# A change to a kernel

A Trainium2 kernel in raw Bass. Each change is traced through the code before it is run; then its result is given, and at the end why.

## The inputs

The reference program's inputs, by name, type and shape:

~~~text
L0_attn_x: float32 [4, 1024, 256]
L0_attn_norm1_w: float32 [256]
L0_attn_Wx: float32 [256, 256]
L0_attn_Wy: float32 [256, 256]
L0_attn_conv_w: float32 [4, 256]
L0_attn_conv_b: float32 [256]
L0_attn_Wi: float32 [256, 256]
L0_attn_Wa: float32 [256, 256]
L0_attn_lam: float32 [256]
L0_attn_Wo: float32 [256, 256]
L0_attn_norm2_w: float32 [256]
L0_attn_Wg: float32 [256, 1024]
L0_attn_Wu: float32 [256, 1024]
L0_attn_Wd: float32 [1024, 256]
L0_ffn_W1: float32 [256, 1024]
L0_ffn_b1: float32 [1024]
L0_ffn_W2: float32 [1024, 256]
L0_ffn_b2: float32 [256]
~~~

## The kernel

This version passes the check below. Parts that the changes do not touch are left out, as marked.

~~~python
from contextlib import ExitStack
import concourse.bass as bass
from concourse import mybir
FP32 = mybir.dt.float32
FP32R = mybir.dt.float32r
ACT = mybir.ActivationFunctionType
ALU = mybir.AluOpType
P = 128
T = 512
TT = T // P
TAPS = 4
LOOKBACK = TAPS - 1
# ... lines 13 to 19 left out
DMA = 16
def griffin_mlp_kernel(nc, x, norm1_w, Wx, Wy, conv_w, conv_b, Wi, Wa, lam, Wo, norm2_w, Wg, Wu, Wd,
                       W1, b1, W2, b2, out):
    B, S, D = x.shape
    H = Wg.shape[1]
    KD = D // P
    KH = H // P
    PAIRS = TT // 2
    CHUNKS = B * S // T
# ... lines 29 to 33 left out
    with ctx:
# ... lines 35 to 39 left out
        w_hi, w_lo = {}, {}
        for n, w in dram.items():
            w_hi[n] = sb(f"w_{n}_hi", [P, w.shape[0] // P, w.shape[1]], FP32R)
            w_lo[n] = sb(f"w_{n}_lo", [P, w.shape[0] // P, w.shape[1]], FP32R)
        WIDTH = KD * H
        raw_of = {}
        with nc.sbuf_tensor("first_tT", [P, 2, KD, T], FP32) as raw:
            first_tT = [raw[:, c, :, :] for c in range(2)]
        with nc.sbuf_tensor("raw_2", [P, WIDTH], FP32) as raw:
            raw_of["2"] = raw[:, :]
# ... lines 50 to 53 left out
        with nc.sbuf_tensor("raw_xyai", [P, 4, KD * D], FP32) as raw:
            for at, n in enumerate("xyai"):
                raw_of[n] = raw[:, at, :]
# ... lines 57 to 62 left out
        with nc.sbuf_tensor("raw_o", [P, KD * D], FP32) as raw:
            raw_of["o"] = raw[:, :]
        h1.append(sb("h1_1", [P, TT, D]))
        with nc.sbuf_tensor("raw_1", [P, WIDTH], FP32) as raw:
            raw_of["1"] = raw[:, :]
        rows = [sb(f"row{i}", [P, TT, D]) for i in range(2)]
        normed = sb("normed", [P, TT, D])
# ... lines 70 to 74 left out
        with nc.sbuf_tensor("raw_gud", [P, 3, WIDTH], FP32) as raw:
            for at, n in enumerate("gud"):
                raw_of[n] = raw[:, at, :]
# ... lines 78 to 83 left out
        VECS = {"n1": 0, "cb": 2, "lam": 4, "n2": 6, "cw": 8, "b1": 16}
# ... lines 85 to 103 left out
        GATE, UP, DOWN, SECOND, MIX = 0, 1, 2, 4, 6
        def vec(name, m):
            return vecs[:, VECS[name] + m:VECS[name] + m + 1]
        pieces = {"x": 2, "y": 2, "a": 1, "i": 1, "o": 1, "g": 2, "u": 2, "d": 2, "1": 2, "2": 2}
        def piece(ap, n, k):
            width = KD * dram[n].shape[1] * (dram[n].shape[0] // D) // pieces[n]
            return ap[:, k * width:(k + 1) * width]
        def flat(tensor):
            return tensor[:, :, :].rearrange("p k n -> p (k n)")
        def pair_of(tile, q):
            return tile[:, 2 * q:2 * q + 2, :].rearrange("p t d -> p (t d)")
        def gate_bank(r):
            return psum[SECOND] if r in (1, 3, 5) else psum[GATE]
# ... lines 117 to 132 left out
        def step_bank(i):
            return psum[(GATE, UP, MIX, MIX + 1)[i % 4]][:, 0:T // 2]
# ... lines 135 to 138 left out
        w_loaded = {n: sem(f"w_{n}_loaded") for n in dram}
        hi_split = {n: sem(f"w_{n}_hi_split") for n in dram}
        lo_split = {n: sem(f"w_{n}_lo_split") for n in dram}
# ... lines 142 to 150 left out
        x0_loaded = [sem(f"x0_loaded{q}") for q in range(PAIRS)]
# ... lines 152 to 171 left out
        tanh_a_ready = sem("tanh_a_ready")
# ... lines 173 to 189 left out
        rms2_rstd = sem("rms2_rstd")
        u_ready = sem("u_ready")
        xh_ready = sem("xh_ready")
        uT_done = sem("uT_done")
# ... lines 194 to 227 left out
        def _(sync):
            def load_x(c):
                sync.dma_start(xs[c % 2][:, :, :],
                               x_dram[c:c + 1, :, :, :].rearrange("c p t d -> (c p) t d")
                               ).then_inc(x_loaded[c % 2], DMA)
            def load_first_x(q):
                sync.dma_start(xs[0][:, 2 * q:2 * q + 2, :],
                               x_dram[0:1, :, 2 * q:2 * q + 2, :].rearrange("c p t d -> (c p) t d")
                               ).then_inc(x0_loaded[q], DMA)
            def load_w(n):
                kt = dram[n].shape[0] // P
                sync.dma_start(raw_of[n].rearrange("p (k n) -> p k n", k=kt),
                               dram[n].rearrange("(k p) n -> p k n", p=P)).then_inc(w_loaded[n], DMA)
            def store_out(c):
                for q in range(PAIRS):
                    sync.wait_ge(out_ready, 4 * c + 2 * q + 2)
                    at = c * PAIRS + q
                    sync.dma_start(out_dram[at:at + 1, :, :, :].rearrange("c p t d -> (c p) t d"),
                                   rows[c % 2][:, 2 * q:2 * q + 2, :]).then_inc(out_stored[c % 2], DMA)
            for q in range(PAIRS):
                load_first_x(q)
            for src, name, n in ((norm1_w, "n1", KD), (conv_b, "cb", KD), (lam, "lam", KD),
                                 (norm2_w, "n2", KD), (b1, "b1", KH)):
                sync.dma_start(vec_rows[VECS[name]:VECS[name] + n, :],
                               src.rearrange("(k p) -> k p", p=P)).then_inc(vecs_loaded, DMA)
            sync.dma_start(vec_rows[VECS["cw"]:VECS["cw"] + TAPS * KD, :],
                           conv_w.rearrange("t (k p) -> (t k) p", p=P)).then_inc(vecs_loaded, DMA)
# ... lines 255 to 259 left out
            sync.dma_start(b2_rows[:, :], b2.partition_broadcast(P)).then_inc(b2_loaded, DMA)
# ... lines 261 to 270 left out
            for tiles in (slice(0, 2), slice(2, 3), slice(3, 4)):
                sync.wait_ge(out_ready, TT * LAST + tiles.stop)
                at = LAST * PAIRS + tiles.start // 2
                cols = slice(tiles.start % 2, (tiles.stop - 1) % 2 + 1)
                sync.dma_start(out_dram[at:at + 1, :, cols, :].rearrange("c p t d -> (c p) t d"),
                               rows[LAST % 2][:, tiles, :]).then_inc(out_stored[LAST % 2], DMA)
            for i in range(2):
                sync.wait_ge(out_stored[i], (CHUNKS // 2 * PAIRS + i) * DMA)
        @block.tensor
        def _(pe):
            def product_step(dst, n, m, k, hi, lo):
                cols = slice(m * P, (m + 1) * P)
                nc.tensor.matmul(dst, w_hi[n][:, k, cols], hi[:, k, :], start=(k == 0), stop=False)
                nc.tensor.matmul(dst, w_hi[n][:, k, cols], lo[:, k, :], start=False, stop=False)
# ... lines 285 to 289 left out
            def product_by_tokens(dst, n, k, hi, lo, start, stop):
                nc.tensor.matmul(dst, hi, w_hi[n][:, k, :], start=start, stop=False, skip_group_check=True)
                nc.tensor.matmul(dst, hi, w_lo[n][:, k, :], start=False, stop=False, skip_group_check=True)
                return nc.tensor.matmul(dst, lo, w_hi[n][:, k, :], start=False, stop=stop, skip_group_check=True)
# ... lines 294 to 299 left out
            def transposed_by_pairs(src, c, ready, done, bank, fillers):
                for q in range(PAIRS):
                    pe.wait_ge(ready, 4 * c + 2 * q + 2)
                    for tt in (2 * q, 2 * q + 1):
                        for f in range(KD):
                            last = nc.tensor.transpose(pair_bank(bank, q)[:, f, (tt % 2) * P:(tt % 2 + 1) * P],
                                                       src[:, tt, f * P:(f + 1) * P], ident[:, :])
                    last.then_inc(done, 1)
                    keep_running(fillers[q], SECOND)
# ... lines 309 to 312 left out
            def split_done(*names):
                for n in names:
                    pe.wait_ge(hi_split[n], pieces[n])
                    pe.wait_ge(lo_split[n], pieces[n])
            def transpose_t(c):
                pe.wait_ge(uT_lo_ready, 2 * c)
                pe.wait_ge(t_ready, 4 * c + 4)
                transposed(normed, tT_done)
            def raw_weight(n):
                return raw_of[n].rearrange("p (k n) -> p k n", k=KD)
# ... lines 323 to 340 left out
            def first_out(bank):
                for q in range(PAIRS):
# ... lines 343 to 362 left out
            def mix_input(c, bank=MIX):
                for m in range(KD):
                    if bank == MIX:
                        pe.wait_ge(tanh_a_ready, 2 * c + m + 1)
# ... lines 367 to 380 left out
            def transpose_u(c):
                pe.wait_ge(u_ready, 4 * c + 4)
                transposed(normed, uT_done)
# ... lines 384 to 421 left out
            def step_up(i):
# ... lines 423 to 432 left out
                for k in range(KD):
                    nc.tensor.matmul(step_bank(i), w_hi["1"][:, k, cols], x1T_hi[:, k, half(q)], start=(k == 0),
                                     stop=False)
                    nc.tensor.matmul(step_bank(i), w_hi["1"][:, k, cols], x1T_lo[:, k, half(q)], start=False,
# ... lines 437 to 440 left out
            def step_tile(i, tt):
                m = i % KH
                at = step_cols(i).start + tt % 2 * P
                first = m == 0 and (tt % 2 == 0 or tt == TT - 1)
                return product_by_tokens(last_sum(tt), "2", m, hid_hi[:, i % SLOTS, at:at + P],
                                         hid_lo[:, i % SLOTS, at:at + P], first, m == KH - 1)
# ... lines 447 to 455 left out
            def last_second():
# ... lines 457 to 459 left out
                for q in range(PAIRS):
# ... lines 461 to 490 left out
                elif r < UNITS + 2:
                    pe.wait_ge(gelu_ready, UNITS)
                    pe.wait_ge(gu_ready, UNITS)
                    pe.wait_ge(hid_hi_ready, UNITS - LAG_UP)
                else:
                    pe.wait_ge(hid_hi_ready, w - 1)
                product(mlp_bank(w)[:, :], "1", m, x1T_hi, x1T_lo).then_inc(w1_done, 1)
            def mlp_down(w):
                c, m = divmod(w, KH)
                pe.wait_ge(hid_lo_ready, w + 1)
                if m == 0 and c >= 1:
                    pe.wait_ge(s2_ready, 2 * c)
                for tt in range(TT):
                    last = product_by_tokens(half_bank(SECOND, tt), "2", m, hid_hi[:, w % SLOTS, toks(tt)],
                                             hid_lo[:, w % SLOTS, toks(tt)], m == 0 and tt % 2 == 0, m == KH - 1)
                last.then_inc(e_done, 1)
            def units(r):
                return 0 <= r < UNITS
            def first_period(r):
                gate_up(r)
                if r == 1:
                    pe.wait_ge(hi_split["d"], pieces["d"])
                    pe.wait_ge(lo_split["d"], 1)
                if r == 5:
                    pe.wait_ge(lo_split["d"], pieces["d"])
                if 1 <= r < KH - 1:
                    down(r - 1)
                if r == 3:
                    split_done("a", "i")
                    mix_decay(1)
                    mix_input(1)
                if r == 6:
                    pe.wait_ge(t_ready, 12)
                    transposed(normed, tT_done, bank=SECOND)
                if r == KH - 1:
                    split_done("o")
                    mix_out(1)
                    down(r - 1)
                    down(r)
                    split_done("x")
                    mix_x(2, [0])
                    transposed_by_pairs(normed, 1, u_ready, uT_done, SECOND, (0, 0))
                    mix_x(2, [1])
            def round_of(r):
                p, m = divmod(r, KH)
                n = p + 1
# ... lines 537 to 567 left out
            def keep_running(times, bank):
                for _ in range(times):
                    nc.tensor.matmul(psum[bank][:, 0:P], ident[:, :], ident[:, :], start=True, stop=True)
            pe.wait_ge(ident_ready, 1)
            keep_running(8, SECOND)
            pe.wait_ge(vecs_loaded, 6 * DMA)
            nc.tensor.transpose(psum[UP][:, 0:NV], vec_rows[:, :], ident[0:NV, 0:NV]).then_inc(vecs_transposed, 1)
            keep_running(1, SECOND)
            transposed_by_pairs(normed, 0, t_ready, tT_done, MIX, (2, 3))
            pe.wait_ge(w_loaded["x"], DMA)
            first_x(0)
            keep_running(7, SECOND)
            pe.wait_ge(vecs_ready, 1)
            pe.wait_ge(w_loaded["a"], DMA)
            first_decay(GATE)
            pe.wait_ge(w_loaded["i"], DMA)
            raw_product(SECOND, "i", xb, wi_done)
            pe.wait_ge(tap_done, 2)
            pe.wait_ge(t_ready, 8)
            transposed(normed, tT_done)
# ... lines 588 to 601 stand in the diff
                round_of(r)
            down(UNITS - 1)
            last_second()
        @block.scalar
        def _(act):
            def square_first_x():
                for q in range(PAIRS):
                    act.wait_ge(x0_loaded[q], DMA)
                    for tt in (2 * q, 2 * q + 1):
                        last = nc.scalar.activation(flat(decay)[:, tt * D:(tt + 1) * D], xs[0][:, tt, :], ACT.Square,
                                                    accum_out=ss1[:, tt:tt + 1])
                    last.then_inc(x_squared, 1)
            def square_x(c):
                act.wait_ge(x_loaded[c % 2], (c // 2 + c % 2) * DMA)
                act.wait_ge(rms1_ms, x_squares(c - 1))
                if c >= 2:
                    act.wait_ge(h_ready, 2 if c == 2 else 2 * c)
                for tt in range(TT):
                    last = nc.scalar.activation(flat(decay)[:, tt * D:(tt + 1) * D], xs[c % 2][:, tt, :], ACT.Square,
                                                accum_out=ss1[:, tt:tt + 1])
                last.then_inc(x_squared, 1)
            def third_norm_t():
                act.wait_ge(uT_done, 2)
                act.wait_ge(rms1_rstd, x_squares(2))
                for tt in range(TT):
                    nc.scalar.activation(normed[:, tt, :], xs[0][:, tt, :], ACT.Copy,
# ... lines 628 to 632 left out
            def split_hi_by_pairs(dst, c, bank, done, ready):
                for q in range(PAIRS):
                    act.wait_ge(done, 2 * c + q + 1)
                    nc.scalar.activation(dst[:, :, half(q)], pair_bank(bank, q), ACT.Copy).then_inc(ready, 1)
            def conv_start(c, m):
# ... lines 638 to 642 left out
                nc.scalar.activation(xb[:, m, :], psum[MIX + m][:, :], ACT.Identity, bias=vec("cb", m),
                                     scale=vec("cw", LOOKBACK * KD + m)).then_inc(tap_done, 1)
# ... lines 645 to 648 left out
            def tanh_decay(c, bank=MIX):
                act.wait_ge(x_squared, x_squares(2 if c == 1 else max(c, 1)))
                for m in range(KD):
                    act.wait_ge(wa_done, 2 * c + m + 1)
                    nc.scalar.activation(decay[:, m, :], psum[bank + m][:, :], ACT.Tanh,
                                         scale=0.5).then_inc(tanh_a_ready, 1)
# ... lines 655 to 661 left out
            def exp_decay(c):
                for m in range(KD):
                    act.wait_ge(tanh_a_ready, 2 * c + m + 1)
                    nc.scalar.activation(decay[:, m, :], decay[:, m, :], ACT.Exp, bias=half_c[:, m:m + 1],
# ... lines 666 to 680 left out
            def gelu_y(c, bank=MIX):
                if c == 1:
                    act.wait_ge(wo_done, PAIRS)
# ... lines 684 to 689 left out
            def square_h1(c):
                act.wait_ge(rms2_ms, h1_squares(c - 1))
                for tt in range(TT):
                    act.wait_ge(h1_ready, 2 * c + tt // 2 + 1)
                    last = nc.scalar.activation(flat(inp)[:, tt * D:(tt + 1) * D], h1[c % 2][:, tt, :], ACT.Square,
                                                accum_out=ss2[:, tt:tt + 1])
                last.then_inc(h1_squared, 1)
            def square_first_h1(c):
                if c:
                    act.wait_ge(rms2_ms, h1_squares(c - 1))
                for q in range(PAIRS):
                    act.wait_ge(h1_ready, 2 * c + q + 1)
                    for tt in (2 * q, 2 * q + 1):
                        last = nc.scalar.activation(flat(inp)[:, tt * D:(tt + 1) * D], h1[c][:, tt, :], ACT.Square,
                                                    accum_out=ss2[:, tt:tt + 1])
                    last.then_inc(h1_squared, 1)
            def first_norm_u(c):
                act.wait_ge(tT_done, 4 + 2 * c)
                for q in range(PAIRS):
                    act.wait_ge(rms2_rstd, 2 * c + q + 1)
                    for tt in (2 * q, 2 * q + 1):
                        nc.scalar.activation(normed[:, tt, :], h1[c][:, tt, :], ACT.Copy,
                                             scale=rstd2[:, tt:tt + 1]).then_inc(u_ready, 1)
# ... lines 713 to 718 left out
            def relu(w):
# ... lines 720 to 724 left out
                nc.scalar.activation(hid_raw[:, w % SLOTS, :], bank[:, :], ACT.Relu,
                                     bias=vec("b1", m)).then_inc(relu_ready, 1)
                if w >= SLOTS:
                    act.wait_ge(e_done, w - SLOTS + 1)
                nc.scalar.activation(hid_hi[:, w % SLOTS, :], bank[:, :], ACT.Relu,
                                     bias=vec("b1", m)).then_inc(hid_hi_ready, 1)
            def step_relu(i):
# ... lines 732 to 736 left out
                nc.scalar.activation(hid_raw[:, i % SLOTS, step_cols(i)], step_bank(i), ACT.Relu,
                                     bias=vec("b1", i % KH)).then_inc(step_relu_ready, 1)
# ... lines 739 to 742 left out
                nc.scalar.activation(hid_hi[:, i % SLOTS, step_cols(i)], step_bank(i), ACT.Relu,
                                     bias=vec("b1", i % KH)).then_inc(step_hi_ready, 1)
            def weight_hi(n, norm=None, ks=None):
                act.wait_ge(w_loaded[n], DMA)
                for k in range(pieces[n]) if ks is None else ks:
                    dst, src = piece(flat(w_hi[n]), n, k), piece(raw_of[n], n, k)
                    if norm:
                        ins = nc.scalar.activation(dst, src, ACT.Copy, scale=vec(norm, k))
                    else:
                        ins = nc.scalar.activation(dst, src, ACT.Copy)
                    ins.then_inc(hi_split[n], 1)
            def units(r):
                return 0 <= r < UNITS
            def first_period(r):
                n = 1
                gelu_gate(r)
                if r == 0:
                    weight_hi("a")
                    weight_hi("i")
                    weight_hi("1", ks=[0])
                if r == 1:
                    weight_hi("1", ks=[1])
                    weight_hi("o")
                    xb_hi(n, [0])
                    weight_hi("2", ks=[0])
                    xb_hi(n, [1])
# ... lines 769 to 777 stand in the diff
                    square_decay(n)
                    act.preload_act_table(ACT.Gelu_apprx_tanh)
                if r == 4:
                    gate_scale(n)
                    act.preload_act_table(ACT.Gelu_apprx_tanh)
                if r == 5:
                    third_norm_t()
                if r == 6:
                    hy_hi(n)
                if r == 7:
                    act.wait_ge(lo_split["2"], pieces["2"])
                    split_hi(tT_hi, tT_done, tT_hi_ready, 2, bank=SECOND)
                    square_first_h1(n)
                    first_norm_u(n)
                    split_hi_by_pairs(uT_hi, n, SECOND, uT_done, uT_hi_ready)
            def round_of(r):
                p, m = divmod(r, KH)
# ... lines 795 to 818 left out
                if mixing:
                    if m == 7:
                        split_hi(uT_hi, uT_done, uT_hi_ready, n)
                if units(r - LAG_UP):
                    relu(r - LAG_UP)
                if mixing:
                    if m == 0:
                        conv_start(n, 0)
                    if m == 4:
                        gate_scale(n)
                        act.preload_act_table(ACT.Gelu_apprx_tanh)
                    if m == 6 and n + 1 < CHUNKS:
                        square_x(n + 1)
            square_first_x()
            act.wait_ge(vecs_transposed, 1)
            nc.scalar.activation(vecs[:, :], psum[UP][:, 0:NV], ACT.Copy).then_inc(vecs_ready, 1)
            act.wait_ge(vecs_ready, 1)
            nc.scalar.activation(sp[:, 0, :], vecs[:, VECS["lam"]:VECS["lam"] + KD], ACT.Abs).then_inc(lam_abs, 1)
            act.wait_ge(lam_abs, 1)
            nc.scalar.activation(sp[:, 1, :], sp[:, 0, :], ACT.Exp, scale=-1.0).then_inc(lam_exp, 1)
            act.wait_ge(tT_done, 1)
            for f in range(KD):
                nc.scalar.activation(first_tT[0][:, f, half(0)], pair_bank(MIX, 0)[:, f, :], ACT.Copy,
                                     scale=vec("n1", f)).then_inc(first_tT_ready, 1)
# ... lines 843 to 849 stand in the diff
            tanh_input(0, bank=SECOND)
# ... lines 851 to 865 stand in the diff
            for r in range(KH, UNITS):
                round_of(r)
            for w in (UNITS - KH - 2, UNITS - KH - 1):
                relu(w)
            for q in range(PAIRS):
                act.wait_ge(x1T_done, 2 * LAST + q + 1)
                nc.scalar.activation(x1T_hi[:, :, half(q)], pair_bank(MIX, q), ACT.Copy).then_inc(x1T_hi_ready, 1)
            for i in range(STEPS):
                step_relu(i)
        @block.vector
        def _(dve):
            def split_lo(dst, hi, hi_ready, ready, c, bank=MIX):
                for f in range(KD):
                    dve.wait_ge(hi_ready, 2 * c + f + 1)
                    nc.vector.tensor_tensor(dst[:, f, :], psum[bank + f][:, :], hi[:, f, :].bitcast(FP32),
                                            ALU.subtract).then_inc(ready, 1)
            def split_lo_by_pairs(dst, hi, c, bank, hi_ready, ready):
                for q in range(PAIRS):
# ... lines 884 to 886 left out
            def first_norm_t():
                for q in range(PAIRS):
                    dve.wait_ge(rms1_rstd, q + 1)
                    for tt in (2 * q, 2 * q + 1):
                        nc.vector.tensor_scalar(normed[:, tt, :], xs[0][:, tt, :], rstd1[:, tt:tt + 1], None,
                                                ALU.mult).then_inc(t_ready, 1)
            def squared_decay():
                dve.wait_ge(xtail_saved, 1)
                for m in range(KD):
                    dve.wait_ge(a_ready, m + 1)
                    nc.vector.tensor_tensor(xv[:, m, 0:T], decay[:, m, :], decay[:, m, :],
                                            ALU.mult).then_inc(a_squared, 1)
                    room(0, [m])
            def convolve_half(c, step, m):
                tap = LOOKBACK - 1 - step
                if step == 0:
                    dve.wait_ge(xhead_ready, c + 1)
                    dve.wait_ge(xraw_ready, 2 * c + m + 1)
                    dve.wait_ge(tap_done, 2 * c + m + 1)
                else:
                    dve.wait_ge(taps_added, taps_done(c, step - 1, m))
                nc.vector.scalar_tensor_tensor(
                    xb[:, m, :], xv[:, m, tap:tap + T], vec("cw", tap * KD + m), xb[:, m, :],
                    ALU.mult, ALU.add).then_inc(taps_added, 1)
            def convolve(c, step):
                for m in range(KD):
                    convolve_half(c, step, m)
# ... lines 914 to 923 left out
            def gated_input(c, ms=range(KD)):
                for m in ms:
                    dve.wait_ge(tanh_i_ready, 2 * c + m + 1)
                    nc.vector.scalar_tensor_tensor(inp[:, m, :], inp[:, m, :], 1.0, xb[:, m, :], ALU.add,
                                                   ALU.mult).then_inc(ix_ready, 1)
            def scan_input(c, m):
                dve.wait_ge(gate_ready, 2 * c + m + 1)
                dve.wait_ge(ix_ready, 2 * c + m + 1)
                nc.vector.tensor_tensor(inp[:, m, :], inp[:, m, :], xv[:, m, 0:T], ALU.mult).then_inc(b_ready, 1)
            def scan(c, m):
# ... lines 934 to 937 left out
                nc.vector.tensor_tensor_scan(xv[:, m, 0:T], decay[:, m, :], inp[:, m, :],
                                             0.0 if begins else h_last[:, m:m + 1],
                                             ALU.mult, ALU.add).then_inc(h_ready, 1)
            def gated(c, ms=range(KD)):
                for m in ms:
# ... lines 943 to 945 left out
                    nc.vector.tensor_tensor(gy[:, m, :], gy[:, m, :], xv[:, m, 0:T],
                                            ALU.mult).then_inc(hy_ready, 1)
# ... lines 948 to 952 left out
            def add_mix(c, q, bank=MIX):
                dve.wait_ge(wo_done, 2 * c + q + 1)
                nc.vector.tensor_tensor(pair_of(h1[c % 2], q), psum[bank + q][:, :], pair_of(xs[c % 2], q),
                                        ALU.add).then_inc(h1_ready, 1)
# ... lines 957 to 967 left out
            def normalise(c, i, q, ready):
                row = rows[c % 2]
                dve.wait_ge(ln_rstd_ready[i], 2 * c + q + 1)
                for tt in (2 * q, 2 * q + 1):
                    nc.vector.tensor_scalar(row[:, tt, :], row[:, tt, :], ln_mv[i][:, tt, 0:1],
                                            ln_rstd[i][:, tt:tt + 1], ALU.subtract, ALU.mult).then_inc(ready, 1)
            def first_sum(c):
                dve.wait_ge(d_done, 8 * c + 8)
                dve.wait_ge(xh_ready, 2 * c + 2)
                if c >= 2:
                    dve.wait_ge(out_stored[c % 2], c // 2 * PAIRS * DMA)
                for q in range(PAIRS):
                    nc.vector.tensor_tensor(pair_of(rows[c % 2], q), psum[DOWN + q][:, :], pair_of(h1[c % 2], q),
                                            ALU.add).then_inc(s1_ready, 1)
            def second_sum(c):
                dve.wait_ge(e_done, 8 * c + 8)
                dve.wait_ge(b2_added, 4 * c + 4)
                for q in range(PAIRS):
                    total = pair_of(rows[c % 2], q)
                    nc.vector.tensor_tensor(total, psum[SECOND + q][:, :], total,
                                            ALU.add).then_inc(s2_ready, 1)
            def gate_times_up(r):
                dve.wait_ge(gelu_ready, r + 1)
                dve.wait_ge(up_done, r + 1)
                nc.vector.tensor_tensor(gu_raw[:, r % SLOTS, :], up_bank(r)[:, :], gu_raw[:, r % SLOTS, :],
                                        ALU.mult).then_inc(gu_ready, 1)
# ... lines 994 to 1006 left out
            def last_tile_sum(tt):
                total = rows[LAST % 2][:, tt, :]
                dve.wait_ge(tile_e_done, tt - 1)
                nc.vector.tensor_tensor(total, last_sum(tt), total, ALU.add).then_inc(s2_ready, 1)
# ... lines 1011 to 1014 left out
            def last_tile_norm(tt):
                total = rows[LAST % 2][:, tt, :]
                dve.wait_ge(ln_rstd_ready[1], 2 * LAST + tt)
                nc.vector.tensor_scalar(total, total, ln_mv[1][:, tt, 0:1], ln_rstd[1][:, tt:tt + 1],
                                        ALU.subtract, ALU.mult).then_inc(out_ready, 1)
            def weight_lo(n, norm=None, ks=None):
                for k in range(pieces[n]) if ks is None else ks:
                    dve.wait_ge(hi_split[n], k + 1)
                    dst, src = piece(flat(w_lo[n]), n, k), piece(raw_of[n], n, k)
                    hi = piece(flat(w_hi[n]), n, k).bitcast(FP32)
                    if norm:
                        ins = nc.vector.scalar_tensor_tensor(dst, src, vec(norm, k), hi, ALU.mult, ALU.subtract)
                    else:
                        ins = nc.vector.tensor_tensor(dst, src, hi, ALU.subtract)
                    ins.then_inc(lo_split[n], 1)
# ... lines 1030 to 1036 left out
            def first_period(r):
# ... lines 1038 to 1042 left out
                if r == 0:
                    convolve_half(n, 1, 0)
                if r == 1:
                    convolve_half(n, 2, 0)
                if r == 2:
                    weight_lo("a")
                if r == 3:
                    weight_lo("y", "n1")
# ... lines 1051 to 1057 left out
                if r == 0:
                    convolve_half(n, 1, 1)
                if r == 1:
                    convolve_half(n, 2, 1)
                    xb_lo(n)
                if r == 2:
                    weight_lo("i")
                    weight_lo("x", "n1")
                if r == 3:
                    weight_lo("1")
                    weight_lo("2")
                    weight_lo("d", ks=[1])
                    weight_lo("o")
                if r == 4:
                    for k in range(KD):
                        scan_input(n, k)
                    scan(n, 0)
                if r == 5:
                    scan(n, 1)
                    gated(n, [1])
                if r == 7:
                    add_mix(n, 1)
                    split_lo(tT_lo, tT_hi, tT_hi_ready, tT_lo_ready, 0, bank=SECOND)
                    first_sum(0)
                    statistics(0, 0, 0, s1_ready)
                    split_lo_by_pairs(uT_lo, uT_hi, 1, SECOND, uT_hi_ready, uT_lo_ready)
                    statistics(0, 0, 1, s1_ready)
            def round_of(r):
# ... lines 1086 to 1098 stand in the diff
                    normalise(s, 1, 0, out_ready)
                    normalise(s, 1, 1, out_ready)
                if m == 5 and mixing:
                    scan_both(n)
                if m == 6 and mixing:
                    for q in range(PAIRS):
                        add_mix(n, q)
                if units(r):
                    gate_times_up(r)
# ... lines 1108 to 1114 stand in the diff
                    if m == 4:
                        gated_input(n)
                    if m == 5:
                        gated(n)
                        hy_lo(n)
                    if m == 7:
                        split_lo(uT_lo, uT_hi, uT_hi_ready, uT_lo_ready, n)
                if m == 3 and second:
                    statistics(s, 1, 0, s2_ready)
# ... lines 1124 to 1133 stand in the diff
                    first_sum(f)
                    statistics(f, 0, 0, s1_ready)
                    statistics(f, 0, 1, s1_ready)
                if m == 3 and second:
                    statistics(s, 1, 1, s2_ready)
                if units(r - LAG_UP):
                    hidden_lo(r - LAG_UP)
            steps = 0
            def lam_stepped(ins):
                nonlocal steps
                steps += 1
                ins.then_inc(lam_step, 1)
                dve.wait_ge(lam_step, steps)
            first_norm_t()
            dve.wait_ge(vecs_ready, 1)
            dve.wait_ge(tT_done, 2)
            for f in range(KD):
                nc.vector.tensor_scalar(first_tT[0][:, f, half(1)], pair_bank(MIX, 1)[:, f, :], vec("n1", f), None,
                                        ALU.mult).then_inc(first_tT_ready, 1)
            lams = vecs[:, VECS["lam"]:VECS["lam"] + KD]
            e, z, s, poly = (sp[:, i, :] for i in (1, 2, 3, 4))
            dve.wait_ge(lam_exp, 1)
            lam_stepped(nc.vector.tensor_scalar(z, e, 2.0, None, ALU.add))
            lam_stepped(nc.vector.reciprocal(s, z))
            lam_stepped(nc.vector.tensor_tensor(s, s, e, ALU.mult))
            lam_stepped(nc.vector.tensor_tensor(z, s, s, ALU.mult))
            lam_stepped(nc.vector.tensor_scalar(poly, z, 1.0 / 17.0, None, ALU.mult))
            for odd in range(15, 5, -2):
                lam_stepped(nc.vector.scalar_tensor_tensor(poly, poly, 1.0 / odd, z, ALU.add, ALU.mult))
            for m in range(KD):
                for step in range(LOOKBACK):
                    convolve_half(0, step, m)
            for odd in range(5, 1, -2):
                lam_stepped(nc.vector.scalar_tensor_tensor(poly, poly, 1.0 / odd, z, ALU.add, ALU.mult))
            lam_stepped(nc.vector.scalar_tensor_tensor(poly, poly, 1.0, s, ALU.add, ALU.mult))
# ... lines 1169 to 1174 stand in the diff
            for f in range(KD):
                nc.vector.tensor_scalar(first_tT[1][:, f, :], psum[MIX + f][:, :], vec("n1", f), None,
                                        ALU.mult).then_inc(first_tT_ready, 1)
# ... lines 1178 to 1188 stand in the diff
            weight_lo("d", ks=[0])
            for r in range(KH):
                first_period(r)
            for r in range(KH, UNITS):
                round_of(r)
            dve.wait_ge(d_done, UNITS)
            dve.wait_ge(xh_ready, 2 * CHUNKS)
            dve.wait_ge(out_stored[LAST % 2], LAST // 2 * PAIRS * DMA)
            for q in range(PAIRS):
                nc.vector.tensor_tensor(pair_of(rows[LAST % 2], q), psum[DOWN + q][:, :], pair_of(h1[LAST % 2], q),
                                        ALU.add).then_inc(s1_ready, 1)
                statistics(LAST, 0, q, s1_ready)
            hidden_lo(UNITS - KH - 2)
            normalise(LAST, 0, 0, x1_ready)
            normalise(LAST, 0, 1, x1_ready)
            hidden_lo(UNITS - KH - 1)
            for q in range(PAIRS):
# ... lines 1206 to 1208 left out
            for i in range(STEPS):
# ... lines 1210 to 1216 left out
                if i == 10:
# ... lines 1218 to 1220 left out
                    nc.vector.tensor_tensor(total, psum[DOWN][:, :], total, ALU.add).then_inc(s2_ready, 1)
# ... lines 1222 to 1230 left out
        def _(pool):
            def first_rms(c, ss, squared, ms_done, rstd, rstd_ready):
                for q in range(PAIRS):
                    tiles = slice(2 * q, 2 * q + 2)
                    pool.wait_ge(squared, 2 * c + q + 1)
                    nc.gpsimd.tensor_scalar(rstd[:, tiles], ss[:, tiles], 1.0 / D, RMS_EPS, ALU.mult,
                                            ALU.add).then_inc(ms_done, 1)
# ... lines 1238 to 1240 left out
            def rms(count, ss, squared, ms_done, rstd, rstd_ready):
                pool.wait_ge(squared, count)
                nc.gpsimd.tensor_scalar(rstd[:, :], ss[:, :], 1.0 / D, RMS_EPS, ALU.mult,
                                        ALU.add).then_inc(ms_done, 1)
                pool.wait_ge(ms_done, count)
                nc.gpsimd.tensor_tensor(rstd[:, :], rstd[:, :], minus_half[:, :], ALU.pow).then_inc(rstd_ready, 1)
            def norm_t(c):
                if c == 1:
                    pool.wait_ge(tT_done, 2)
                elif c >= 2:
                    pool.wait_ge(uT_done, 2 * c)
                pool.wait_ge(rms1_rstd, x_squares(c))
                for tt in range(TT):
                    nc.gpsimd.tensor_scalar(normed[:, tt, :], xs[c % 2][:, tt, :], rstd1[:, tt:tt + 1], 0.0,
                                            ALU.mult, ALU.add).then_inc(t_ready, 1)
# ... lines 1256 to 1267 left out
            def norm_u(c):
                rms(h1_squares(c), ss2, h1_squared, rms2_ms, rstd2, rms2_rstd)
                pool.wait_ge(tT_done, 2 * c + 2)
                pool.wait_ge(rms2_rstd, h1_squares(c))
                for tt in range(TT):
                    nc.gpsimd.tensor_scalar(normed[:, tt, :], h1[c % 2][:, tt, :], rstd2[:, tt:tt + 1], 0.0,
                                            ALU.mult, ALU.add).then_inc(u_ready, 1)
            def add_x_h1(c):
                pool.wait_ge(u_ready, 4 * c + 4)
                for q in range(PAIRS):
                    total = pair_of(h1[c % 2], q)
                    nc.gpsimd.tensor_tensor(total, total, pair_of(xs[c % 2], q), ALU.add).then_inc(xh_ready, 1)
            def ln_scale(c, i, q):
                pool.wait_ge(mv_done[i], 2 * c + q + 1)
                pair_rstd = ln_rstd[i][:, 2 * q:2 * q + 2]
                nc.gpsimd.tensor_scalar(pair_rstd, ln_mv[i][:, 2 * q:2 * q + 2, 1], 1.0, LN_EPS, ALU.mult,
                                        ALU.add).then_inc(ve_done[i], 1)
                pool.wait_ge(ve_done[i], 2 * c + q + 1)
                nc.gpsimd.tensor_tensor(pair_rstd, pair_rstd, minus_half[:, 0:2],
                                        ALU.pow).then_inc(ln_rstd_ready[i], 1)
            def add_b2(c):
                row = rows[c % 2]
                pool.wait_ge(x1T_done, 2 * c + 2)
                for tt in range(TT):
                    nc.gpsimd.tensor_tensor(row[:, tt, :], row[:, tt, :], b2_rows[:, :],
                                            ALU.add).then_inc(b2_added, 1)
            def gate_hi(r):
                pool.wait_ge(gu_ready, r + 1)
                if r >= SLOTS:
# ... lines 1297 to 1308 stand in the diff
                mixing, first, second = n < CHUNKS, 0 <= f < CHUNKS, 0 <= s < CHUNKS
                if p == 0:
                    gate_hi(r)
                    if r == 3:
                        rms(x_squares(2), ss1, x_squared, rms1_ms, rstd1, rms1_rstd)
                    if r == 7:
# ... lines 1315 to 1320 stand in the diff
                    if m == 1:
# ... lines 1322 to 1328 stand in the diff
                    for q in range(PAIRS):
                        ln_scale(s, 1, q)
                if m == 3 and first:
                    add_b2(f)
                if mixing:
                    if m == 6:
                        norm_u(n)
                        if n + 1 < CHUNKS:
                            rms(x_squares(n + 1), ss1, x_squared, rms1_ms, rstd1, rms1_rstd)
                    if m == 7:
                        if n + 1 < CHUNKS:
                            norm_t(n + 1)
                        add_x_h1(n)
            nc.gpsimd.memset(ident[:, :], 0.0).then_inc(ident_zero, 1)
            nc.gpsimd.memset(minus_half[:, :], -0.5)
            pool.wait_ge(ident_zero, 1)
            nc.gpsimd.affine_select(out=ident[:, :], in_=ident[:, :], compare_op=ALU.not_equal, fill=1.0,
                                    base=0, pattern=[[-1, P]], channel_multiplier=1).then_inc(ident_ready, 1)
            head(0)
            first_rms(0, ss1, x_squared, rms1_ms, rstd1, rms1_rstd)
            pool.wait_ge(t_ready, 4)
            rms(x_squares(1), ss1, x_squared, rms1_ms, rstd1, rms1_rstd)
            norm_t(1)
# ... lines 1352 to 1362 stand in the diff
                ln_scale(LAST, 0, q)
            add_b2(LAST)
            for q in range(PAIRS):
                ln_scale(LAST - 1, 1, q)
            ln_scale(LAST, 1, 0)
            for tt in (2, 3):
                pool.wait_ge(mv_done[1], 2 * LAST + tt)
                tile_rstd = ln_rstd[1][:, tt:tt + 1]
                nc.gpsimd.tensor_scalar(tile_rstd, ln_mv[1][:, tt:tt + 1, 1], 1.0, LN_EPS, ALU.mult,
                                        ALU.add).then_inc(ve_done[1], 1)
                pool.wait_ge(ve_done[1], 2 * LAST + tt)
                nc.gpsimd.tensor_tensor(tile_rstd, tile_rstd, minus_half[:, 0:1],
                                        ALU.pow).then_inc(ln_rstd_ready[1], 1)
_INS = ["L0_attn_x", "L0_attn_norm1_w", "L0_attn_Wx", "L0_attn_Wy", "L0_attn_conv_w", "L0_attn_conv_b",
        "L0_attn_Wi", "L0_attn_Wa", "L0_attn_lam", "L0_attn_Wo", "L0_attn_norm2_w", "L0_attn_Wg",
        "L0_attn_Wu", "L0_attn_Wd", "L0_ffn_W1", "L0_ffn_b1", "L0_ffn_W2", "L0_ffn_b2"]
_OUTS = [((4, 1024, 256), "float32")]
# ... lines 1380 to 1397 left out
~~~

## The check

Each version is built for the chip and then run in the instruction-level simulator with its race detector on. The run must end, and the outputs must be finite and agree with the reference within bounds. A version can fail by a data race, a semaphore race, a deadlock, NaN or inf, wrong values, a read of memory that it has not written, or a refusal by the build. The simulator fills memory that was never written with NaN and refuses most reads of bytes that still belong to an earlier tile.

## Change 1, to the kernel above

~~~diff
--- before.py
+++ after.py
@@ -588,14 +588,12 @@
             pe.wait_ge(w_loaded["y"], DMA)
             raw_product(DOWN, "y", first_tT[0], wy_done)
             first_x(1)
-            pe.wait_ge(tanh_a_ready, KD)
-            keep_running(4, GATE)
             pe.wait_ge(w_loaded["o"], DMA)
             pe.wait_ge(tanh_i_ready, KD)
             first_out(SECOND)
             pe.wait_ge(gy_ready, KD)
             raw_product(DOWN, "y", first_tT[1], wy_done)
-            transposed_by_pairs(normed, 0, u_ready, uT_done, GATE, (3, 5))
+            transposed_by_pairs(normed, 0, u_ready, uT_done, GATE, (0, 5))
             for r in range(KH):
                 first_period(r)
             for r in range(KH, UNITS):
@@ -769,9 +767,11 @@
                 if r == 2:
                     weight_hi("x", "n1")
                     weight_hi("y", "n1")
+                    weight_hi("d", ks=[1])
                 if r == 3:
                     weight_hi("2", ks=[1])
                     square_x(2)
+                    act.preload_act_table(ACT.Exp)
                     tanh_decay(n)
                     exp_decay(n)
                     tanh_input(n)
@@ -843,7 +843,7 @@
             conv_start(0, 0)
             conv_start(0, 1)
             square_x(1)
-            weight_hi("g", "n2", ks=[0])
+            weight_hi("g", "n2")
             tanh_decay(0, bank=GATE)
             act.wait_ge(consts_ready, 1)
             exp_decay(0)
@@ -851,15 +851,14 @@
             gate_scale(0)
             act.preload_act_table(ACT.Gelu_apprx_tanh)
             gelu_y(0, bank=DOWN)
-            weight_hi("g", "n2", ks=[1])
-            weight_hi("u", "n2", ks=[0])
+            weight_hi("u", "n2")
             conv_start(1, 0)
             conv_start(1, 1)
             square_first_h1(0)
-            weight_hi("u", "n2", ks=[1])
             first_norm_u(0)
             split_hi_by_pairs(uT_hi, 0, GATE, uT_done, uT_hi_ready)
             gelu_y(1, bank=DOWN)
+            weight_hi("d", ks=[0])
             act.wait_ge(lo_split["g"], pieces["g"])
             for r in range(KH):
                 first_period(r)
@@ -1086,13 +1085,11 @@
                 p, m = divmod(r, KH)
                 n, f, s = p + 1, p - 1, p - 2
                 mixing, first, second = n < CHUNKS, 0 <= f < CHUNKS, 0 <= s < CHUNKS
-                if m == 1 and first:
+                if r == KH or m == 1 and f >= 1 and first:
                     normalise(f, 0, 0, x1_ready)
                     normalise(f, 0, 1, x1_ready)
                 if m == 2 and first:
                     split_lo(x1T_lo, x1T_hi, x1T_hi_ready, x1T_lo_ready, f)
-                if m == 2 and p == 1:
-                    convolve(n, 2)
                 if m == 3 and second:
                     second_sum(s)
                 if m == 4 and second:
@@ -1108,7 +1105,11 @@
                 if mixing:
                     if m == 0 and p >= 2:
                         split_lo(tT_lo, tT_hi, tT_hi_ready, tT_lo_ready, n - 2)
-                    if m == 1:
+                    if r == KH:
+                        convolve_half(n, 0, 0)
+                    if r == KH + 1:
+                        convolve_half(n, 1, 0)
+                    if m == 1 and p >= 2:
                         convolve(n, 0)
                     if m == 2:
                         xb_lo(n)
@@ -1124,10 +1125,14 @@
                 if units(r):
                     gate_lo(r)
                 if mixing:
-                    if m == 1:
+                    if r == KH:
+                        convolve_half(n, 0, 1)
+                    if r == KH + 1:
+                        convolve_half(n, 1, 1)
+                        convolve(n, 2)
+                    if m == 1 and p >= 2:
                         convolve(n, 1)
-                        if p > 1:
-                            convolve(n, 2)
+                        convolve(n, 2)
                     if m == 4:
                         room(n)
                 if m == 0 and f >= 1 and first:
@@ -1169,6 +1174,7 @@
             lam_stepped(nc.vector.tensor_scalar(z, lams, 0.0, -0.5 * C_CONST, ALU.max, ALU.mult))
             nc.vector.scalar_tensor_tensor(half_c[:, :], poly, -C_CONST, z, ALU.mult,
                                            ALU.add).then_inc(consts_ready, 1)
+            weight_lo("g", "n2", ks=[0])
             squared_decay()
             gated_input(0, [0])
             dve.wait_ge(tT_done, 4)
@@ -1178,11 +1184,13 @@
             gated_input(0, [1])
             scan_both(0)
             gated(0)
+            weight_lo("g", "n2", ks=[1])
             add_mix(0, 0, bank=SECOND)
             convolve_half(1, 0, 0)
             add_mix(0, 1, bank=SECOND)
+            dve.wait_ge(rms2_rstd, 1)
             convolve_half(1, 0, 1)
-            weight_lo("g", "n2")
+            dve.wait_ge(rms2_rstd, 2)
             weight_lo("u", "n2", ks=[0])
             split_lo_by_pairs(uT_lo, uT_hi, 0, GATE, uT_hi_ready, uT_lo_ready)
             weight_lo("u", "n2", ks=[1])
@@ -1297,12 +1305,6 @@
                     pool.wait_ge(d_done, r - SLOTS + 1)
                 nc.gpsimd.tensor_scalar(gu_hi[:, r % SLOTS, :], gu_raw[:, r % SLOTS, :], 1.0, 0.0, ALU.mult,
                                         ALU.add).then_inc(gu_hi_ready, 1)
-            def weight_hi(n, norm=None, ks=None):
-                pool.wait_ge(w_loaded[n], DMA)
-                for k in range(pieces[n]) if ks is None else ks:
-                    nc.gpsimd.tensor_scalar(piece(flat(w_hi[n]), n, k), piece(raw_of[n], n, k),
-                                            vec(norm, k) if norm else 1.0, 0.0,
-                                            ALU.mult, ALU.add).then_inc(hi_split[n], 1)
             def round_of(r):
                 p, m = divmod(r, KH)
                 n, f, s = p + 1, p - 1, p - 2
@@ -1315,6 +1317,9 @@
                         first_rms(n, ss2, h1_squared, rms2_ms, rstd2, rms2_rstd)
                         add_x_h1(n)
                     return
+                if r == KH:
+                    for q in range(PAIRS):
+                        ln_scale(0, 0, q)
                 if mixing:
                     if m == 0:
                         head(n)
@@ -1322,7 +1327,7 @@
                         tail(n)
                 if r < UNITS:
                     gate_hi(r)
-                if m == 0 and first:
+                if m == 0 and f >= 1 and first:
                     for q in range(PAIRS):
                         ln_scale(f, 0, q)
                 if m == 3 and second:
@@ -1352,11 +1357,9 @@
             tail(0)
             head(1)
             first_rms(0, ss2, h1_squared, rms2_ms, rstd2, rms2_rstd)
-            weight_hi("d")
+            add_x_h1(0)
             tail(1)
             pool.wait_ge(b2_loaded, DMA)
-            add_x_h1(0)
-            pool.wait_ge(lo_split["u"], pieces["u"])
             for r in range(UNITS):
                 round_of(r)
             for q in range(PAIRS):
~~~

### Trace

**Step 1. The hunks in order.**
- PE prologue: a `tanh_a_ready` wait and four GATE fillers go; the `transposed_by_pairs` fillers change from (3, 5) to (0, 5). Banks GATE and SECOND.
- ACT `first_period`: `weight_hi("d", ks=[1])` is added at r == 2, and a preload of Exp at r == 3.
- ACT prologue: g is split whole before `tanh_decay`, u whole before `conv_start(1, 0)`, and `weight_hi("d", ks=[0])` follows `gelu_y(1)`.
- DVE `round_of`: the normalise of chunk 0 moves to r == KH, and the convolution of chunk 2 is spread over r = 8 and 9.
- DVE prologue: `weight_lo("g")` is cut into two pieces and moved, and two `rms2_rstd` waits are added.
- Pool: `weight_hi` is deleted with its call for d and the `lo_split["u"]` wait; `add_x_h1(0)` goes before `tail(1)`; `ln_scale(0, 0, q)` goes to the head of r == KH.

**Step 2. PE prologue.** Does losing `pe.wait_ge(tanh_a_ready, KD)` expose GATE, which `first_decay(GATE)` writes and `tanh_decay(0, bank=GATE)` reads? The next printed GATE write is `transposed_by_pairs(normed, 0, u_ready, uT_done, GATE, ...)`. It stands behind `pe.wait_ge(tanh_i_ready, KD)`, `gy_ready` and `u_ready`. ACT issues `tanh_decay(0)` well before `tanh_input(0)`, and the PSUM page gives ACT a strict FIFO queue, so the reads precede. Dropping the fillers removes only writes of scratch products. No fault here.

**Step 3. Who now raises `hi_split["d"]`.** `pieces["d"]` is 2. Before, Pool ran `weight_hi("d")` in its prologue: two increments, with no MLP round in front of them. Now ACT raises it twice: once in the prologue through `weight_hi("d", ks=[0])`, giving 1, and once in `first_period(2)`, giving 2. The deleted Pool call was the only other printed writer.

Consumers: DVE `weight_lo("d", ks=[0])` waits for 1, which the prologue gives. DVE `weight_lo("d", ks=[1])` at r == 3 waits for 2. PE `first_period(1)` runs `pe.wait_ge(hi_split["d"], pieces["d"])`, a wait for 2. No hunk alters that PE line.

**Step 4. Can ACT reach the second increment while PE stands at r == 1?** By hand:
- PE r = 0: `gate_up(0)`; the `1 <= r` test keeps `down` out.
- PE r = 1: `gate_up(1)`, then the wait for `hi_split["d"]` >= 2. The value is 1.
- ACT r = 0: `gelu_gate(0)`, then weights a, i and piece 0 of 1.
- ACT r = 1: `gelu_gate(1)`, piece 1 of 1, o, `xb_hi`, piece 0 of 2, `xb_hi`.
- ACT r = 2: `gelu_gate(2)` is first, before `if r == 2:` with x, y and then d piece 1.

`gelu_gate(2)` takes unit 2's gate product. Its body and that of `gate_up` are left out. The printed lines fix the numbering: `gate_times_up(r)` needs `gelu_ready` and `up_done` at r + 1, and `gate_bank(r)` gives unit 1 bank SECOND and unit 2 bank GATE. PE makes unit 2 through `gate_up(2)`, called at the top of `first_period(2)`, after the blocked wait. PE is one in-order stream: a wait at r = 1 stops everything behind it.

So PE waits for ACT's d piece 1, ACT waits in `gelu_gate(2)` for PE's `gate_up(2)`, and `gate_up(2)` stands behind PE's wait. The cycle is closed on every schedule.

**Step 5. Is there an escape?** Could `gate_up(1)` also make unit 2? The calls are one per r, and `gate_up(r)` for r = 0 to 7 covers eight units of `KH`; the printed calls show no lead. Could DVE or Pool raise the count? Pool's `weight_hi` is deleted, and DVE's `weight_lo` raises only `lo_split`. Could the second piece come from the prologue? The diff shows `ks=[0]` there. The cycle stays.

**Step 6. DVE prologue.** Do the new `rms2_rstd` waits block? `dve.wait_ge(rms2_rstd, 1)` needs Pool `first_rms(0, ss2, ...)`, which needs `h1_squared` from `square_first_h1(0)`, which needs `h1_ready` 1 and 2. DVE's `add_mix(0, 0)` and `add_mix(0, 1)` both stand before the waits. `conv_start(1, ...)` stands before `square_first_h1` on ACT, with its waits left out; it does not visibly need the later `convolve_half(1, 0, 1)`. `weight_lo("g", ks=[0])` waits for `hi_split["g"]` >= 1, raised before `tanh_decay(0)`. These lines close as far as printed.

**Step 7. Pool.** `add_x_h1(0)` waits for `u_ready` 4, raised by ACT's `first_norm_u(0)`, whose `rms2_rstd` comes from the `first_rms` just above it in Pool order. h1[0] is changed only after the last `u_ready`, so ACT's reads of it for the norm are done. The removed `lo_split["u"]` wait stood before `gate_hi(0)`; `gate_hi` still waits for `gu_ready`, which DVE raises after its `weight_lo("u")` calls. The raw d bytes were already read by DVE at r == 3, so ACT's read at r == 2 lengthens no lifetime.

**Step 8. The round r == KH.** DVE's normalise waits for `ln_rstd_ready[0]`, raised by the moved `ln_scale(0, 0, q)` at the head of Pool's r = 8; its `mv_done` comes from the `statistics` in DVE r = 7. `convolve_half(2, 0, 0)` needs `xhead_ready` 3 and `tap_done` 5; Pool `head(2)` follows the `ln_scale` calls, and ACT `conv_start(2, 0)` is at m == 0. `convolve_half(2, 0, 1)` needs `tap_done` 6, whose `conv_start(2, 1)` is in lines left out; nothing is concluded there.

**Step 9. Operands.** ACT's Copy from SBUF fp32 into `w_hi` is the form already used for the other weights. `preload_act_table(ACT.Exp)` touches no buffer. No new operand shows an illegality.

**Step 10. Weighing.** The one fault found is the cycle of steps 3 to 5. It occurs in the second MLP unit, before the rounds of step 8, and does not depend on timing. No earlier race shows in the printed lines. The forecast is a deadlock: PE held at `hi_split["d"]` >= 2 with the value 1, ACT held in `gelu_gate(2)`. The remaining doubt is in the unseen bodies of `gate_up` and `gelu_gate`.

Verdict before the run: it deadlocks (chance of passing: 4 in 100).

### Result

The version deadlocked.

~~~text
DeadlockException: Deadlock detected!
simulate(): machine quiescent with 5 timeline(s) still parked — deadlock:
  Core 0: ACT waits for PE, PE waits for ACT.
  Core 0: ACT is stuck at I-4260 (EventSemaphore, just before kernel.py:715): gate_done (Sem189) is 2 and must be >= 3. PE I-280 (Matmult, kernel.py:285) would add 1, but comes 19 instructions after I-260, where PE is stuck; 61 more instructions would add to it.
  Core 0: PE is stuck at I-260 (EventSemaphore, just before kernel.py:291): w_d_hi_split (Sem119) is 1 and must be >= 2. ACT I-4269 (Activation, kernel.py:750) would add 1, but comes 6 instructions after I-4260, where ACT is stuck.
  Core 0: PL is stuck at I-6858 (EventSemaphore, just before kernel.py:1306): gu_ready (Sem192) is 2 and must be >= 3. DVE I-5456 (TensorTensor, kernel.py:991) would add 1, but comes 1 instruction after I-5455, where DVE is stuck; 61 more instructions would add to it.
  Core 0: SP is stuck at I-76 (DMACopy, kernel.py:230): xh_ready (Sem185) is 2 and must be >= 4. PL I-6888 (TensorTensor, kernel.py:1287) would add 1, but comes 18 instructions after I-6858, where PL is stuck; 13 more instructions would add to it.
  Core 0: DVE is stuck at I-5455 (EventSemaphore, just before kernel.py:991): gelu_ready (Sem191) is 2 and must be >= 3. ACT I-4261 (Activation, kernel.py:715) would add 1, but comes 1 instruction after I-4260, where ACT is stuck; 61 more instructions would add to it.
~~~

## Trying a fix

Steps 3 to 5 found it: PE I-260 waits for w_d_hi_split 2 at value 1; ACT's I-4269 lies behind gate_done 3, PE's unit 2. The repair waits for 1 at r == 1 and takes the full wait to r == 5, where down(4) first needs piece 1.

~~~diff
--- before.py
+++ after.py
@@ -510,7 +510,8 @@
                 gate_up(r)
                 if r == 1:
-                    pe.wait_ge(hi_split["d"], pieces["d"])
+                    pe.wait_ge(hi_split["d"], 1)
                     pe.wait_ge(lo_split["d"], 1)
                 if r == 5:
+                    pe.wait_ge(hi_split["d"], pieces["d"])
                     pe.wait_ge(lo_split["d"], pieces["d"])
                 if 1 <= r < KH - 1:
~~~

Each piece of d holds four row tiles, so down(0) to down(3) likely need only piece 0. PE can then reach gate_up(2), ACT can split piece 1 at r == 2, and the wait at r == 5 covers down(4). The new risk is a wrong tile count per piece; the hidden risk is the moved convolution in rounds 8 and 9, with conv_start(2, 1) left out. Both seem modest beside the direct cure. Chance of passing: 85 in 100.

The patched version passed the check.

The run confirms that waits for 1 at r == 1 and 2 at r == 5 break the cycle and that the rounds behind it finish; no chip ran it. The patch cures the fault and gives up no part of the change. What `down` reads was a guess at left-out lines, backed by the `lo_split["d"]` waits. The `hi_split["d"]` wait at r == 5 adds no order: `lo_split["d"]` at 2 already follows it through DVE.

## Why change 1 failed

The deciding rule comes from the code and the message: an in-order engine cannot pass a wait to reach what the other engine needs. Before the change, Pool's `weight_hi("d")` made both increments ahead of its rounds, with no unit of PE's work in between, so a wait for all pieces at r == 1 was harmless.

A chip would hang too (not run): the Trainium skill's page on hangs names unsatisfiable semaphore waits as a cause.

The trace in hindsight. Steps 3 to 5 decided it and hold. Step 4 inferred from numbering, with `gate_up` and `gelu_gate` left out, that unit 2 comes from `gate_up(2)`. The message bears this out: the instruction that would raise `gate_done` to 3 comes after PE's blocked wait. The doubt in step 10 is closed the same way.

Step 6 rested on the unseen waits of `conv_start`; the failing run got past the prologue, so no deadlock lay there. Step 8 left `conv_start(2, 1)` open, and the failing run stopped before r == KH. The patched version passed, so the check finds no deadlock or race in those rounds. No second fault showed.

To carry over. When the production of a weight's pieces moves to an engine that makes the later piece inside the rounds, compare each consumer's wait count with what that engine has raised by that round, and check whether its next increment stands behind work of the waiting engine.
